# Two-layer transformer forward pass with softmax attention and mixture-of-experts feed-forward

A Trainium2 kernel in raw Bass, and a series of changes to it. Each change is traced through the code, then its result is given.

The kernel runs phase by phase, each phase with its own SBUF and PSUM tensors and its own semaphores, and `start` raises most semaphores to `FIRST` so that `count(n)` means n events. In `attention_phase`, 16 heads of 8 blocks give 128 steps, and each block has 32 units: the tensor engine forms a unit of scores in `A`, the vector engine reduces it to a maximum in `PM`, and the negated block maxima go to `neg`. GpSimd splits `neg` into three bf16 parts, `turn_shift` transposes them into `TN`, and `place_shift` on the scalar engine copies them into extra rows of `KB`. The scores are then formed again in `SB` with that shift included, exponentiated into `PR`, and multiplied with the values into `PV`. Inside the phase's block, semaphore counts order the engines: `a_done` and `a_free` for `A`, `b_done` and `b_free` for `SB`, `p_free` for `PR`, and `shift_turned` and `shift_ready` for `TN`.

## The inputs

The reference program's inputs, by name, type and shape:

~~~text
L0_attn_x: float32 [1, 4096, 256]
L0_attn_Wq: float32 [256, 256]
L0_attn_bq: float32 [256]
L0_attn_Wk: float32 [256, 256]
L0_attn_bk: float32 [256]
L0_attn_Wv: float32 [256, 256]
L0_attn_bv: float32 [256]
L0_attn_Wo: float32 [256, 256]
L0_attn_bo: float32 [256]
L0_ffn_gate_w: float32 [2, 256]
L0_ffn_w1: float32 [2, 256, 1024]
L0_ffn_b1: float32 [2, 1024]
L0_ffn_w2: float32 [2, 1024, 256]
L0_ffn_b2: float32 [2, 256]
L0_ffn_sw1: float32 [256, 1024]
L0_ffn_sb1: float32 [1024]
L0_ffn_sw2: float32 [1024, 256]
L0_ffn_sb2: float32 [256]
L1_attn_w_qkv: float32 [768, 256]
L1_attn_b_qkv: float32 [768]
L1_attn_w_g1: float32 [16, 256]
L1_attn_b_g1: float32 [16]
L1_attn_w_g2: float32 [256, 16]
L1_attn_b_g2: float32 [256]
L1_attn_w_out: float32 [256, 256]
L1_attn_b_out: float32 [256]
L1_attn_ln_g: float32 [256]
L1_attn_ln_b: float32 [256]
L1_ffn_router_w: float32 [256, 64]
L1_ffn_router_b: float32 [64]
L1_ffn_w1: float32 [64, 256, 64]
L1_ffn_b1: float32 [64, 64]
L1_ffn_w2: float32 [64, 64, 256]
L1_ffn_b2: float32 [64, 256]
L1_ffn_sw1: float32 [2, 256, 512]
L1_ffn_sb1: float32 [2, 512]
L1_ffn_sw2: float32 [2, 512, 256]
L1_ffn_sb2: float32 [2, 256]
~~~

## The kernel

This version passes the check below. Parts that the changes do not touch are left out, as marked.

~~~python
from contextlib import ExitStack
import concourse.bass as bass
from concourse import mybir
F32 = mybir.dt.float32
F32R = mybir.dt.float32r
BF16 = mybir.dt.bfloat16
ALU = mybir.AluOpType
ACT = mybir.ActivationFunctionType
AX = mybir.AxisListType
P = 128
D = 256
KC = D // P
T = 4096
TB = 512
NB = T // TB
TT = TB // P
HEADS = 16
HD = D // HEADS
EPS = 1e-5
def ds(i, n):
    return bass.ds(i * n, n)
def alone(eng, passed):
    eng.sem_inc(passed, 1)
def feature_major(ap):
    return ap.rearrange("(k p) n -> p k n", p=P)
def column(ap):
    return ap.rearrange("(c p) -> p c", p=P)
def product3(nc, out, w, x, first, last):
    nc.tensor.matmul(out, w[0], x[0], start=first, stop=False)
    nc.tensor.matmul(out, w[0], x[1], start=False, stop=False)
    return nc.tensor.matmul(out, w[1], x[0], start=False, stop=last)
def project3(nc, out, w, x, cols, first=True, last=True):
    for k in range(KC):
        mm = product3(nc, out, [v[:, k, cols] for v in w], [v[:, k, :] for v in x],
                      first and k == 0, last and k == KC - 1)
    return mm
class PhaseSemaphores:
    def __init__(self, nc, phase):
        self.nc, self.phase, self.held, self.from_zero = nc, phase, [], []
    def __call__(self, name, from_zero=False):
        self.held.append(self.nc.alloc_semaphore(f"{self.phase}_{name}"))
        if from_zero:
            self.from_zero.append(len(self.held) - 1)
        return self.held[-1]
    def start(self):
        for n, s in enumerate(self.held):
            if n not in self.from_zero:
                self.nc.gpsimd.sem_inc(s, FIRST)
        self.nc.all_engine_barrier()
    def __enter__(self):
        return self
    def __exit__(self, *_):
        self.nc.clear_and_free_semaphores(self.held)
        self.nc.all_engine_barrier()
FIRST = 1
def count(events):
    return events + FIRST
class LayerNorm:
    def __init__(self, name, nc, sb, sem, ones, xT, x_ready, mean_ps, var_ps):
# ... lines 60 to 117 left out
NATURAL = [("L0_attn_Wq", 2), ("L0_attn_Wk", 2), ("L0_attn_Wv", 2), ("L0_attn_Wo", 2),
           ("L1_attn_w_qkv", 6), ("L1_attn_w_out", 2)]
CHUNKS = sum(n for _, n in NATURAL)
def chunk_of(name):
    at = 0
    for n, c in NATURAL:
        if n == name:
            return at * P
        at += c
def setup_phase(nc, d, K):
    with ExitStack() as ctx:
        sb = lambda n, s, t: ctx.enter_context(nc.sbuf_tensor(n, s, t))
# ... lines 130 to 133 left out
        ps = ctx.enter_context(nc.psum_tensor("setup_ps", [P, 4, TB], F32))
# ... lines 135 to 138 left out
        GROUPS = CHUNKS // 2
        LOADS = len(NATURAL) + 2
        with nc.Block() as block:
            @block.sync
            def _(sp):
                at = 0
                for name, c in NATURAL:
                    sp.dma_start(natural[:, at:at + c, :],
                                 d[name].rearrange("(c p) n -> p c n", p=P)).then_inc(loaded, 16)
                    at += c
                sp.dma_start(g1_nat[:, :], d["L1_attn_w_g1"]).then_inc(loaded, 16)
                sp.dma_start(g2_nat[:, :, :],
                             d["L1_attn_w_g2"].rearrange("(k p) n -> p k n", p=P)).then_inc(loaded, 16)
            @block.gpsimd
            def _(pool):
                nc.gpsimd.memset(ident[:, :], 0.0).then_inc(zeroed, 1)
                nc.gpsimd.memset(K["ones"][:, :], 1.0 / D).then_inc(consts, 1)
                nc.gpsimd.memset(K["eps"][:, :], EPS).then_inc(consts, 1)
                pool.wait_ge(zeroed, 1)
                nc.gpsimd.affine_select(out=ident[:, :], in_=ident[:, :], compare_op=ALU.not_equal,
                                        fill=1.0, base=0, pattern=[[-1, P]],
                                        channel_multiplier=1).then_inc(consts, 1)
            @block.tensor
            def _(pe):
                pe.wait_ge(consts, 3)
                pe.wait_ge(loaded, 16 * LOADS)
                for g in range(GROUPS):
                    if g >= 4:
                        pe.wait_ge(lo_done, g - 3)
                    for c in range(2):
                        for k in range(KC):
                            mm = nc.tensor.transpose(
                                ps[:, g % 4, k * D + c * P:k * D + (c + 1) * P],
                                natural[:, 2 * g + c, k * P:(k + 1) * P], ident[:, :])
                    mm.then_inc(turned, 1)
                pe.wait_ge(lo_done, GROUPS)
                for k in range(KC):
                    nc.tensor.transpose(ps[:, 0, k * HD:(k + 1) * HD], g1_nat[:, k * P:(k + 1) * P],
                                        ident[0:HD, 0:HD])
                for k in range(KC):
                    mm = nc.tensor.transpose(ps[0:HD, 1, k * P:(k + 1) * P], g2_nat[:, k, :],
                                             ident[:, :])
                mm.then_inc(turned, 1)
            @block.scalar
            def _(act):
                act.wait_ge(consts, 3)
                nc.scalar.copy(K["ident_b"][:, :], ident[:, :]).then_inc(ident_b, 1)
                for g in range(GROUPS):
                    act.wait_ge(turned, g + 1)
                    nc.scalar.copy(wt_hi[:, :, g * D:(g + 1) * D],
                                   ps[:, g % 4, :].rearrange("p (k n) -> p k n", k=KC)).then_inc(hi_done, 1)
                act.wait_ge(turned, GROUPS + 1)
                nc.scalar.copy(K["g1_hi"][:, :, :],
                               ps[:, 0, 0:KC * HD].rearrange("p (k n) -> p k n", k=KC)).then_inc(hi_done, 1)
                nc.scalar.copy(K["g2_hi"][:, :], ps[0:HD, 1, 0:D]).then_inc(hi_done, 1)
            @block.vector
            def _(dve):
                for g in range(GROUPS):
                    dve.wait_ge(hi_done, g + 1)
                    nc.vector.tensor_tensor(
                        wt_lo[:, :, g * D:(g + 1) * D], ps[:, g % 4, :].rearrange("p (k n) -> p k n", k=KC),
                        wt_hi[:, :, g * D:(g + 1) * D].bitcast(F32), ALU.subtract).then_inc(lo_done, 1)
                dve.wait_ge(hi_done, GROUPS + 2)
                nc.vector.tensor_tensor(
                    K["g1_lo"][:, :, :], ps[:, 0, 0:KC * HD].rearrange("p (k n) -> p k n", k=KC),
                    K["g1_hi"][:, :, :].bitcast(F32), ALU.subtract)
                nc.vector.tensor_tensor(K["g2_lo"][:, :], ps[0:HD, 1, 0:D],
                                        K["g2_hi"][:, :].bitcast(F32), ALU.subtract)
PARTS = 3
def qkv0_phase(nc, d, K, V_all):
    with ExitStack() as ctx:
        sb = lambda n, s, t: ctx.enter_context(nc.sbuf_tensor(n, s, t))
        sem = ctx.enter_context(PhaseSemaphores(nc, "qkv0"))
        ps = lambda n, s: ctx.enter_context(nc.psum_tensor(n, s, F32))
# ... lines 213 to 218 left out
        v_bias = sb("v_bias", [P, D], F32)
        turn_ps, ln_ps = ps("turn_ps", [P, KC, TB]), ps("ln_ps", [P, 2, TB])
        qk_ps, v_ps = ps("qk_ps", [P, 2, TB]), ps("v_ps", [P, 2, TB])
        passed = sem("passed")
        x_loaded, bias_loaded, turned, xT_ready = sem("x_loaded"), sem("bias_loaded"), sem("turned0"), sem("xT_ready")
# ... lines 224 to 227 left out
        WQK = [(K["wt_hi"], K["wt_lo"])]
# ... lines 229 to 232 left out
        with nc.Block() as block:
            @block.sync
            def _(sp):
# ... lines 236 to 238 left out
                with sp.Fori(0, NB) as i:
# ... lines 240 to 243 left out
                    for c in range(4):
                        sp.wait_ge(low_ready, count(i * 4 + c + 1))
                        alone(sp, passed)
                        dst = d["QS"] if c < 2 else d["KS"]
                        sp.dma_start(
                            dst.rearrange("j (k p) n -> p k j n", p=P)[:, c % 2, :, ds(i, TB)],
# ... lines 250 to 253 left out
            def _(pe):
                with pe.Fori(0, NB) as i:
# ... lines 256 to 264 left out
                    for c in range(4):
                        if c < 2:
                            pe.wait_ge(rest_ready, count(4 * i + c))
                        else:
                            pe.wait_ge(rest_ready, count(4 * i + c - 1))
                        if c == 0:
# ... lines 271 to 284 left out
            def _(act):
                act.wait_ge(bias_loaded, count(48))
                with act.Fori(0, NB) as i:
# ... lines 288 to 292 left out
                    for c in range(4):
                        act.wait_ge(qk_done, count(4 * i + c + 1))
                        if c < 2:
                            act.wait_ge(rest_ready, count(4 * i))
                            act.wait_ge(qk_stored, count(64 * i))
                        else:
                            act.wait_ge(rest_ready, count(4 * i + c - 1))
                        bias = qk_bias[:, c:c + 1]
# ... lines 301 to 313 left out
                        nc.vector.tensor_tensor(rest[:, c % 2, :], full[:, c % 2, :], parts[:, c, 0, :],
                                                ALU.subtract).then_inc(rest_ready, 1)
                        dve.wait_ge(mid_ready, count(4 * i + c + 1))
                        nc.vector.tensor_tensor(parts[:, c, 2, :], rest[:, c % 2, :], parts[:, c, 1, :],
                                                ALU.subtract).then_inc(low_ready, 1)
                    for t in range(TT // 2):
                        dve.wait_ge(v_done, count(2 * i + t + 1))
                        nc.vector.tensor_tensor(
                            V_all[:, bass.ds(i * TT + 2 * t, 2), :],
                            v_ps[:, t, :].rearrange("p (a n) -> p a n", a=2),
                            v_bias[:, :].unsqueeze(1).to_broadcast([P, 2, D]), ALU.add).then_inc(v_ready, 1)
MC = T // P
QUADS = MC // 4
STACK = 6 * HD
ROWS = STACK + PARTS
K_PARTS = (0, 0, 0, 1, 1, 2)
Q_PARTS = (0, 1, 2, 0, 1, 0)
SCALE = 1.0 / D ** 0.5
def attention_phase(nc, d, K, V_all):
    with ExitStack() as ctx:
        sb = lambda n, s, t: ctx.enter_context(nc.sbuf_tensor(n, s, t))
        sem = ctx.enter_context(PhaseSemaphores(nc, "att"))
        ps = lambda n, s: ctx.enter_context(nc.psum_tensor(n, s, F32))
        QST = sb("QST", [P, 2, T], BF16)
        KA = sb("KA", [P, 2, TB], BF16)
        KB = sb("KB", [P, 2, TB], BF16)
        VH = sb("VH", [P, 2, MC, 2 * HD], F32)
        PR = sb("PR", [P, 4, 2, TB], F32)
        PM = sb("PM", [P, 2, TT, NB], F32)
        neg = sb("neg", [P, 2, TT], F32)
        neg_rest = sb("neg_rest", [P, TT], F32)
        NM = sb("NM", [P, TT, 4], BF16)
        OS = sb("OS", [P, 2, TB], F32)
        OG = sb("OG", [2 * HD, 3, TB], F32)
        O2 = sb("O2", [2 * HD, 3, TB], F32)
        SB = ps("SB", [P, 2, 2, TB])
        A = ps("A", [P, 2, TB])
        PV = ps("PV", [P, TB])
        TN = ps("TN", [P, TB])
        q_loaded = [sem(f"q_loaded{i}") for i in range(2)]
        ka_loaded = [sem(f"ka_loaded{i}") for i in range(2)]
        kb_loaded = [sem(f"kb_loaded{i}") for i in range(2)]
        passed = sem("passed")
        rows_set, ones_set, vh_ready = sem("rows_set"), sem("ones_set"), sem("vh_ready")
        b_done = sem("b_done")
        a_done = sem("a_done")
        b_free = sem("b_free")
        a_free = sem("a_free")
        p_free = sem("p_free")
        os_free = sem("os_free")
        AHEAD = 2
        neg_ready, neg_high, neg_left, neg_parts = (
            sem("neg_ready"), sem("neg_high"), sem("neg_left"), sem("neg_parts"))
        shift_turned, shift_ready = sem("shift_turned"), sem("shift_ready")
        pv_read, groups_moved, half_sums, o_stored = (
            sem("pv_read"), sem("groups_moved", from_zero=True), sem("half_sums"),
            sem("o_stored", from_zero=True))
        STEPS = HEADS * NB
        UNITS = TT * NB
        LOAD = 16 * len(K_PARTS)
        def in_steps(eng, body):
            with eng.Fori(0, HEADS // 2) as pair:
                for hp in range(2):
                    with eng.Fori(0, NB // 2 - 1) as two:
                        for par in range(2):
                            body(pair * NB + two + hp * (NB // 2), pair, hp, None, par)
                    for nb in (NB - 2, NB - 1):
                        body(pair * NB + (hp * NB + nb) // 2, pair, hp, nb, nb % 2)
        sem.start()
        with nc.Block() as block:
            @block.sync
            def _(sp):
# ... lines 386 to 389 left out
                def load_k(dst, par, head, nb, signal):
                    load_stack(dst[:, par, :], "KS", K_PARTS, head, slice(nb * TB, (nb + 1) * TB),
                               signal[par])
                def head_loads(h, hp, following):
                    for nb in range(NB):
                        t = h * NB + nb
                        sp.wait_ge(b_done, count(t * (2 * QUADS)))
                        load_k(KB, (nb + 1) % 2, h if nb + 1 < NB else following, (nb + 1) % NB, kb_loaded)
                        sp.wait_ge(a_done, count((t + 1) * UNITS))
                        load_k(KA, nb % 2, h if nb + 2 < NB else following, (nb + 2) % NB, ka_loaded)
                        if nb == 0:
                            load_stack(QST[:, 1 - hp, :], "QS", Q_PARTS, following, slice(0, T),
                                       q_loaded[1 - hp])
                load_k(KA, 0, 0, 0, ka_loaded)
                load_stack(QST[:, 0, :], "QS", Q_PARTS, 0, slice(0, T), q_loaded[0])
                load_k(KA, 1, 0, 1, ka_loaded)
                load_k(KB, 0, 0, 0, kb_loaded)
                with sp.Fori(0, HEADS // 2 - 1) as pair:
                    for hp in range(2):
                        head_loads(pair * 2 + hp, hp, pair * 2 + (hp + 1))
                head_loads(HEADS - 2, 0, HEADS - 1)
                head_loads(HEADS - 1, 1, 0)
            @block.tensor
            def _(pe):
                def unit_a(block, u, par, slot):
                    i, j = divmod(u, NB)
                    pe.wait_ge(a_free, count(block * UNITS + (u + 1)))
                    nc.tensor.matmul(A[:, u % 2, :], KA[0:STACK, par, i * P:(i + 1) * P],
                                     QST[0:STACK, slot, j * TB:(j + 1) * TB],
                                     start=True, stop=True).then_inc(a_done, 1)
                def chunk_b(step, m, par, slot):
                    pair, e = divmod(m, 2)
                    if e == 0:
                        pe.wait_ge(b_free, count(step * (2 * QUADS) + (pair + 1)))
                    mm = nc.tensor.matmul(SB[:, pair % 2, e, :], QST[0:ROWS, slot, m * P:(m + 1) * P],
                                          KB[0:ROWS, par, :], start=True, stop=True)
                    if e == 1:
                        mm.then_inc(b_done, 1)
                def values(step, q, slot):
                    if q == 0:
                        pe.wait_ge(pv_read, count(step))
                    pe.wait_ge(b_free, count(step * (2 * QUADS) + (AHEAD + 2 * q + 2)))
                    for r in range(4):
                        m = 4 * q + r
                        mm = nc.tensor.matmul(PV[32 * r:32 * r + 32, :], VH[:, slot, m, :],
                                              PR[:, m // 2 % 4, r % 2, :],
                                              start=(q == 0), stop=(q == QUADS - 1))
                    mm.then_inc(p_free, 1)
                def turn_shift(block):
                    pe.wait_ge(neg_parts, count(block + 1))
                    pe.wait_ge(shift_ready, count(block))
                    for i in range(TT):
                        mm = nc.tensor.matmul(TN[STACK:ROWS, i * P:(i + 1) * P], NM[:, i, 0:PARTS],
                                              K["ident_b"][:, :], start=True, stop=True)
                    mm.then_inc(shift_turned, 1)
                def step(half, pair, hp, nb, par):
                    t = half * 2 + par
                    for q in range(1, QUADS + 1):
                        a_block, a_par = (t + 1, 1 - par) if q < 6 else (t + 2, par)
                        a_next = nb == NB - 1 or (nb == NB - 2 and q >= 6)
                        a_slot = 1 - hp if a_next else hp
                        if q == 6:
                            pe.wait_ge(ka_loaded[par], count((half + 2) * LOAD))
                            if nb == NB - 2:
                                pe.wait_ge(q_loaded[1 - hp], count((pair + (hp + 1)) * LOAD))
                        b_next = q == QUADS
                        if b_next:
                            pe.wait_ge(kb_loaded[1 - par], count((half + (par + 1)) * LOAD))
                            pe.wait_ge(shift_ready, count(t + 2))
                        for r in range(4):
                            chunk_b(t + 1 if b_next else t, 4 * (q % QUADS) + r,
                                    1 - par if b_next else par, 1 - hp if b_next and nb == NB - 1 else hp)
                            unit_a(a_block, 4 * ((q + 2) % QUADS) + r, a_par, a_slot)
                        if q == 1:
                            pe.wait_ge(vh_ready, count(pair * 2 + (hp + 1)))
                        values(t, q - 1, hp)
                        if q == 6:
                            turn_shift(t + 1)
                pe.wait_ge(rows_set, count(1))
                pe.wait_ge(q_loaded[0], count(LOAD))
                pe.wait_ge(ka_loaded[0], count(LOAD))
                for u in range(UNITS):
                    unit_a(0, u, 0, 0)
                pe.wait_ge(ka_loaded[1], count(LOAD))
                for u in range(8):
                    unit_a(1, u, 1, 0)
                turn_shift(0)
                pe.wait_ge(kb_loaded[0], count(LOAD))
                pe.wait_ge(shift_ready, count(1))
                for r in range(4):
                    chunk_b(0, r, 0, 0)
                    unit_a(1, 8 + r, 1, 0)
                in_steps(pe, step)
            @block.scalar
            def _(act):
                def exp_pair(step, pair):
                    if pair % 2 == 0:
                        act.wait_ge(p_free, count(step * QUADS + (pair // 2 + 1)))
                    act.wait_ge(b_done, count(step * (2 * QUADS) + (pair + 1)))
                    nc.scalar.activation(PR[:, pair % 4, :, :], SB[:, pair % 2, :, :], ACT.Exp,
                                         scale=SCALE).then_inc(b_free, 1)
                def place_shift(block, par):
                    act.wait_ge(shift_turned, count(block + 1))
                    nc.scalar.copy(KB[STACK:ROWS, par, :], TN[STACK:ROWS, :]).then_inc(shift_ready, 1)
                def step(half, pair, hp, nb, par):
                    t = half * 2 + par
                    for q in range(1, QUADS):
                        exp_pair(t, 2 * q)
                        if q == QUADS - 1:
                            place_shift(t + 1, 1 - par)
                        exp_pair(t, 2 * q + 1)
                    exp_pair(t + 1, 0)
                    exp_pair(t + 1, 1)
                    act.wait_ge(p_free, count((t + 1) * QUADS + AHEAD))
                    act.wait_ge(os_free, count(t + 1))
                    nc.scalar.copy(OS[:, par, :], PV[:, :]).then_inc(pv_read, 1)
                act.sem_inc(b_free, AHEAD)
                place_shift(0, 0)
                exp_pair(0, 0)
                exp_pair(0, 1)
                in_steps(act, step)
            @block.vector
            def _(dve):
                def unit_max(block, u, par):
                    dve.wait_ge(a_done, count(block * UNITS + (u + 1)))
                    i, j = divmod(u, NB)
                    nc.vector.tensor_reduce(PM[:, par, i, j:j + 1], A[:, u % 2, :], AX.X,
                                            ALU.max).then_inc(a_free, 1)
                def block_max(block, par):
                    for u in range(UNITS):
                        unit_max(block, u, par)
                    dve.wait_ge(a_free, count((block + 1) * UNITS + AHEAD))
                    nc.vector.tensor_reduce(neg[:, par, :], PM[:, par, :, :], AX.X, ALU.max,
                                            negate=True).then_inc(neg_ready, 1)
                nc.vector.memset(QST[STACK:ROWS, :, :], 1.0).then_inc(rows_set, 1)
                dve.sem_inc(a_free, AHEAD)
                with dve.Fori(0, STEPS // 2) as two:
                    for par in range(2):
                        block_max(two * 2 + par, par)
                block_max(STEPS, 0)
                for u in range(12):
                    unit_max(STEPS + 1, u, 1)
            @block.gpsimd
            def _(pool):
                def values_of(head, slot):
                    nc.gpsimd.tensor_copy(VH[:, slot, :, 0:HD],
                                          V_all[:, :, bass.ds(head * HD, HD)]).then_inc(vh_ready, 1)
                def shift_parts(block, par):
                    pool.wait_ge(neg_ready, count(block + 1))
                    pool.wait_ge(shift_turned, count(block))
                    alone(pool, passed)
                    nc.gpsimd.tensor_copy(NM[:, :, 0], neg[:, par, :]).then_inc(neg_high, 1)
                    pool.wait_ge(neg_high, count(block * 2 + 1))
                    nc.gpsimd.tensor_tensor(neg_rest[:, :], neg[:, par, :], NM[:, :, 0],
# ... lines 544 to 548 left out
                    nc.gpsimd.tensor_tensor(NM[:, :, 2], neg_rest[:, :], NM[:, :, 1],
                                            ALU.subtract).then_inc(neg_parts, 1)
                def step(t, h, hp, nb, par, block_of_head, next_head):
                    shift_parts(t + 1, 1 - par)
                    if next_head is not None:
                        pool.wait_ge(p_free, count(h * (NB * QUADS) + AHEAD))
                        alone(pool, passed)
                        values_of(next_head, 1 - hp)
                    pool.wait_ge(pv_read, count(t + 1))
                    pool.wait_ge(os_free, count(t + AHEAD))
                    alone(pool, passed)
                    for g in range(3):
# ... lines 561 to 568 left out
                    nc.gpsimd.tensor_tensor(O2[:, 2, :], O2[:, 0, :], O2[:, 1, :],
                                            ALU.add).then_inc(os_free, 1)
                    pool.wait_ge(os_free, count(t + 1 + AHEAD))
                    alone(pool, passed)
                    cols = bass.ds(block_of_head * TB, TB)
# ... lines 574 to 576 left out
                    pool.wait_ge(o_stored, (t + 1) * 32)
                pool.sem_inc(p_free, AHEAD)
                pool.sem_inc(os_free, AHEAD)
                nc.gpsimd.memset(VH[:, :, :, HD:2 * HD], 1.0).then_inc(ones_set, 1)
                pool.wait_ge(ones_set, count(1))
                values_of(0, 0)
                shift_parts(0, 0)
                with pool.Fori(0, HEADS // 2 - 1) as pair:
                    for hp in range(2):
                        for nb in range(NB):
                            step(pair * (2 * NB) + (hp * NB + nb), pair * 2 + hp, hp, None, nb % 2, nb,
                                 pair * 2 + (hp + 1) if nb == 0 else None)
                for hp in range(2):
                    h = HEADS - 2 + hp
                    for nb in range(NB):
                        step(h * NB + nb, h, hp, None, nb % 2, nb, h + 1 if nb == 0 and hp == 0 else None)
def cut_weights(nc, name, items, width):
    with ExitStack() as ctx:
        raw = ctx.enter_context(nc.sbuf_tensor(f"{name}_raw", [P, 2, width], F32))
# ... lines 596 to 598 left out
        def staged(n, like):
            a, b = like.shape[1], like.shape[2]
            return raw[0:like.shape[0], n % 2, 0:a * b].rearrange("p (a b) -> p a b", a=a)
        with nc.Block() as block:
            @block.sync
            def _(sp):
                for n, (src, hi, lo) in enumerate(items):
                    if n >= 2:
                        sp.wait_ge(lo_done, n - 1)
                    sp.dma_start(staged(n, hi), src).then_inc(loaded[n % 2], 16)
            @block.scalar
            def _(act):
                for n, (src, hi, lo) in enumerate(items):
                    act.wait_ge(loaded[n % 2], 16 * (n // 2 + 1))
                    nc.scalar.copy(hi, staged(n, hi)).then_inc(hi_done, 1)
            @block.vector
            def _(dve):
                for n, (src, hi, lo) in enumerate(items):
                    dve.wait_ge(hi_done, n + 1)
                    nc.vector.tensor_tensor(lo, staged(n, hi), hi.bitcast(F32),
                                            ALU.subtract).then_inc(lo_done, 1)
HID = 1024
HC = HID // P
EXPERTS0 = 3
def ffn0_phase(nc, d, K):
    with ExitStack() as wctx:
        wsb = lambda n, s, t: wctx.enter_context(nc.sbuf_tensor(n, s, t))
# ... lines 626 to 634 left out
def ffn0_blocks(nc, d, K, w1, w2):
    with ExitStack() as ctx:
        sb = lambda n, s, t: ctx.enter_context(nc.sbuf_tensor(n, s, t))
        sem = ctx.enter_context(PhaseSemaphores(nc, "ffn0"))
        ps = lambda n, s: ctx.enter_context(nc.psum_tensor(n, s, F32))
# ... lines 640 to 650 left out
        gate = [sb(f"gate_{p}", [P, KC, P], F32R) for p in ("hi", "lo")]
        proj_ps, ln_ps = ps("proj_ps", [P, KC, TB]), ps("f0_ln_ps", [P, 2, TB])
        h_ps, y_ps = ps("h_ps", [P, 2, TB]), ps("y_ps", [P, KC, TB])
        (consts, diffed, num_loaded, x_loaded, rden, o_full, o_hi, o_lo, proj_done, x1_ready, gate_done,
         masks, h_done, full_ready, hi_ready, lo_ready, y_used, y_done, x2_ready, x2_stored) = (
# ... lines 656 to 661 left out
        C = EXPERTS0 * HC
        CONST_LOADS = 16 * 9
        sem.start()
        with nc.Block() as block:
# ... lines 666 to 688 left out
            def _(pe):
                def hidden(i, c):
                    e = c // HC
                    x = (ln.hi, ln.lo) if e == 0 else masked[e - 1]
                    if c == HC:
                        pe.wait_ge(masks, count(4 * (i + 1)))
                    pe.wait_ge(hi_ready, count(C * i + c - 1)) if c else pe.wait_ge(hi_ready, count(C * i))
                    project3(nc, h_ps[:, c % 2, :], [w[:, e, :, :] for w in w1], x,
                             slice(c % HC * P, (c % HC + 1) * P)).then_inc(h_done, 1)
# ... lines 698 to 722 left out
            def _(act):
# ... lines 724 to 727 left out
                with act.Fori(0, NB) as i:
# ... lines 729 to 731 left out
                    for c in range(C):
                        act.wait_ge(h_done, count(C * i + c + 1))
                        if c == 0:
                            act.wait_ge(y_used, count(C * i))
                        elif c >= 2:
                            act.wait_ge(y_used, count(C * i + c - 1))
                        nc.scalar.activation(h_full[:, c % 2, :], h_ps[:, c % 2, :], ACT.Relu,
# ... lines 739 to 790 left out
def qkv1_phase(nc, d, K, R):
    with ExitStack() as ctx:
        sb = lambda n, s, t: ctx.enter_context(nc.sbuf_tensor(n, s, t))
        sem = ctx.enter_context(PhaseSemaphores(nc, "qkv1"))
        ps = lambda n, s: ctx.enter_context(nc.psum_tensor(n, s, F32))
# ... lines 796 to 799 left out
        v_bias = sb("p1_v_bias", [P, D], F32)
        ln_ps, qk_ps, v_ps, g_ps = (ps(n, [P, 2, TB]) for n in ("p1_ln_ps", "p1_qk_ps", "p1_v_ps", "p1_g_ps"))
        (consts, x_loaded, qk_done, qk_ready, gh_done, gh_full_ready, gh_hi_ready, gh_lo_ready, g_done,
         g_ready, v_done, v_ready) = (sem(n) for n in (
# ... lines 804 to 809 left out
        with nc.Block() as block:
            @block.sync
            def _(sp):
                def col(dst, src):
                    sp.dma_start(dst, src, allow_slow_non_contiguous=True).then_inc(consts, 16)
                col(qk_bias[:, :], column(d["L1_attn_b_qkv"][0:2 * D]))
                col(g1_bias[:, :], d["L1_attn_b_g1"].rearrange("(p c) -> p c", c=1))
                col(g2_bias[:, :], column(d["L1_attn_b_g2"]))
                sp.dma_start(v_bias[:, :], d["L1_attn_b_qkv"][2 * D:3 * D].partition_broadcast(P)).then_inc(consts, 16)
                with sp.Fori(0, NB) as i:
                    sp.wait_ge(ln.centred, count(i))
                    sp.dma_start(x2[:, :, :], feature_major(d["X2T"])[:, :, ds(i, TB)]).then_inc(x_ready, 16)
# ... lines 822 to 850 left out
            def _(act):
                act.wait_ge(consts, count(64))
                with act.Fori(0, NB) as i:
# ... lines 854 to 860 left out
                    for c in range(4):
                        act.wait_ge(qk_done, count(4 * i + c + 1))
                        dst = R["Q1"] if c < 2 else R["K1"]
                        nc.scalar.activation(dst[:, c % 2, ds(i, TB)], qk_ps[:, c % 2, :],
                                             ACT.Silu if c < 2 else ACT.Identity,
                                             bias=qk_bias[:, c:c + 1]).then_inc(qk_ready, 1)
                    for c in range(KC):
# ... lines 868 to 871 left out
            def _(dve):
                dve.wait_ge(consts, count(64))
                with dve.Fori(0, NB) as i:
                    ln.vector(dve, i)
                    dve.wait_ge(gh_hi_ready, count(i + 1))
                    nc.vector.tensor_tensor(gh[1][:, :], gh_full[:, :], gh[0][:, :].bitcast(F32),
                                            ALU.subtract).then_inc(gh_lo_ready, 1)
                    for t in range(TT // 2):
                        dve.wait_ge(v_done, count(2 * i + t + 1))
                        nc.vector.tensor_tensor(
                            R["V1"][:, bass.ds(i * TT + 2 * t, 2), :],
                            v_ps[:, t, :].rearrange("p (a n) -> p a n", a=2),
                            v_bias[:, :].unsqueeze(1).to_broadcast([P, 2, D]), ALU.add).then_inc(v_ready, 1)
def kv1_phase(nc, d, K, R):
    with ExitStack() as ctx:
        sb = lambda n, s, t: ctx.enter_context(nc.sbuf_tensor(n, s, t))
        sem = ctx.enter_context(PhaseSemaphores(nc, "kv1"))
        ps = lambda n, s: ctx.enter_context(nc.psum_tensor(n, s, F32))
# ... lines 890 to 892 left out
        kv_full = sb("kv_full", [P, KC, P], F32)
        turn_ps, kv_ps = ps("k_turn_ps", [P, 2, TB]), ps("kv_ps", [P, KC, TB])
        copied_even = sem("copied_even")
        mask_set, max_ready, exp_ready, turned, copied_odd, kv_done, r_ready, full_ready, hi_ready = (
            sem(n) for n in ("mask", "max", "exp", "turned", "copied_odd", "done", "r", "full", "hi"))
        PAIRS = MC // 2
        with nc.Block() as block:
            @block.gpsimd
            def _(pool):
                view = mask[:, :].rearrange("p (b j) -> p b j", j=HD)
                nc.gpsimd.memset(mask[:, :], 1.0).then_inc(mask_set, 1)
                pool.wait_ge(mask_set, 1)
                nc.gpsimd.affine_select(out=view, in_=view, compare_op=ALU.is_ge, fill=0.0, base=0,
                                        pattern=[[-HD, P // HD], [0, HD]],
                                        channel_multiplier=1).then_inc(mask_set, 1)
                pool.wait_ge(mask_set, 2)
                nc.gpsimd.affine_select(out=view, in_=view, compare_op=ALU.is_ge, fill=0.0, base=HD - 1,
                                        pattern=[[HD, P // HD], [0, HD]],
                                        channel_multiplier=-1).then_inc(mask_set, 1)
            @block.vector
            def _(dve):
                for k in range(KC):
                    nc.vector.tensor_reduce(neg_max[:, k:k + 1], R["K1"][:, k, :], AX.X, ALU.max,
                                            negate=True).then_inc(max_ready, 1)
                for m in range(1, PAIRS, 2):
# ... lines 918 to 934 left out
            def _(act):
                for k in range(KC):
                    act.wait_ge(max_ready, k + 1)
                    nc.scalar.activation(R["K1"][:, k, :], R["K1"][:, k, :], ACT.Exp,
                                         bias=neg_max[:, k:k + 1],
                                         accum_out=total[:, k:k + 1]).then_inc(exp_ready, 1)
                for m in range(0, PAIRS, 2):
                    act.wait_ge(turned, m + 1)
                    nc.scalar.copy(k_tok[:, 2 * m:2 * m + 2, :],
                                   turn_ps[:, 0, :].rearrange("p (a n) -> p a n", a=2)
                                   ).then_inc(copied_even, 1)
                act.wait_ge(full_ready, KC)
                nc.scalar.copy(R["kv"][0][:, :, :], kv_full[:, :, :]).then_inc(hi_ready, 1)
# ... lines 948 to 967 left out
def out1_phase(nc, d, K, R):
    with ExitStack() as ctx:
        sb = lambda n, s, t: ctx.enter_context(nc.sbuf_tensor(n, s, t))
        sem = ctx.enter_context(PhaseSemaphores(nc, "out1"))
        ps = lambda n, s: ctx.enter_context(nc.psum_tensor(n, s, F32))
# ... lines 973 to 985 left out
            def _(sp):
                for dst, name in ((gain, "L1_attn_ln_g"), (offset, "L1_attn_ln_b"), (bias, "L1_attn_b_out")):
                    sp.dma_start(dst[:, :], column(d[name]), allow_slow_non_contiguous=True).then_inc(consts, 16)
                with sp.Fori(0, NB) as i:
                    sp.wait_ge(x3_ready, count(i))
                    sp.dma_start(x2[:, :, :], feature_major(d["X2T"])[:, :, ds(i, TB)]).then_inc(x_loaded, 16)
                    sp.wait_ge(x3_ready, count(i + 1))
                    sp.dma_start(feature_major(d["X3T"])[:, :, ds(i, TB)], x3[:, :, :]).then_inc(x3_stored, 16)
                sp.wait_ge(x3_stored, count(16 * NB))
            @block.tensor
            def _(pe):
                with pe.Fori(0, NB) as i:
                    pe.wait_ge(q_lo, count(i + 1))
                    pe.wait_ge(o_ready, count(i))
                    for k in range(KC):
                        mm = product3(nc, att_ps[:, k, :], [w[:, k, :] for w in R["kv"]],
                                      [v[:, k, :] for v in q], True, True)
                    mm.then_inc(att_done, 1)
                    ln.tensor(pe, i)
                    pe.wait_ge(ln.lo_ready, count(i + 1))
                    pe.wait_ge(x3_ready, count(i))
                    for n in range(KC):
                        mm = project3(nc, out_ps[:, n, :], (K["wt_hi"], K["wt_lo"]), (ln.hi, ln.lo),
                                      slice(wout + n * P, wout + (n + 1) * P))
                    mm.then_inc(out_done, 1)
            @block.scalar
            def _(act):
                act.wait_ge(consts, count(48))
                with act.Fori(0, NB) as i:
                    act.wait_ge(att_done, count(i))
                    nc.scalar.copy(q[0][:, :, :], R["Q1"][:, :, ds(i, TB)]).then_inc(q_hi, 1)
                    act.wait_ge(att_done, count(i + 1))
                    nc.scalar.copy(o[:, :, :], att_ps[:, :, :]).then_inc(o_ready, 1)
                    ln.scalar_std(act, i, K["eps"])
                    act.wait_ge(ln.normed, count(i + 1))
                    for k in range(KC):
                        nc.scalar.activation(ln.xc[:, k, :], ln.xn[:, k, :], ACT.Identity,
                                             bias=offset[:, k:k + 1], scale=gain[:, k:k + 1]).then_inc(affine, 1)
                    act.wait_ge(gated, count(i + 1))
                    nc.scalar.copy(ln.hi[:, :, :], ln.xn[:, :, :]).then_inc(ln.hi_ready, 1)
# ... lines 1026 to 1046 left out
E = 64
TOP = 8
EH = 64
PAIRS = E * EH // P
SH = 1024
SC = SH // P
def moe_phase(nc, d, K):
    with ExitStack() as wctx:
        wsb = lambda n, s, t: wctx.enter_context(nc.sbuf_tensor(n, s, t))
# ... lines 1056 to 1064 left out
        G = 16
# ... lines 1066 to 1084 left out
def moe_blocks(nc, d, K, w1, w2, s1, s2, rw):
    with ExitStack() as ctx:
        sb = lambda n, s, t: ctx.enter_context(nc.sbuf_tensor(n, s, t))
        sem = ctx.enter_context(PhaseSemaphores(nc, "moe"))
        ps = lambda n, s: ctx.enter_context(nc.psum_tensor(n, s, F32))
# ... lines 1090 to 1116 left out
        C = SC + PAIRS
        sem.start()
        with nc.Block() as block:
            @block.sync
            def _(sp):
                def col(dst, src):
                    sp.dma_start(dst, src, allow_slow_non_contiguous=True).then_inc(consts, 16)
                sp.dma_start(r_bias[:, :], d["L1_ffn_router_b"].partition_broadcast(P)).then_inc(consts, 16)
                col(b1[:, :], column(d["L1_ffn_b1"].rearrange("e h -> (e h)")))
                col(s_b1[:, :], column(d["L1_ffn_sb1"].rearrange("e h -> (e h)")))
                for s in range(2):
                    col(s_b2[:, s, :], column(d["L1_ffn_sb2"][s]))
                    sp.dma_start(b2_raw[s * E:(s + 1) * E, :], d["L1_ffn_b2"]).then_inc(consts, 16)
                with sp.Fori(0, NB) as i:
                    sp.wait_ge(x4_ready, count(i))
                    sp.dma_start(x3[:, :, :], feature_major(d["X3T"])[:, :, ds(i, TB)]).then_inc(x_ready, 16)
                    sp.wait_ge(out_ready, count(2 * (i + 1)))
                    sp.dma_start(out_dram[:, ds(i, TT), :], out_tok).then_inc(out_stored, 16)
                sp.wait_ge(out_stored, count(16 * NB))
# ... lines 1136 to 1249 left out
            def _(dve):
# ... lines 1251 to 1255 left out
                with dve.Fori(0, NB) as i:
# ... lines 1257 to 1262 left out
                    dve.wait_ge(logit_ready, count(i + 1))
                    nc.vector.tensor_reduce(row_max[:, :], logits[:, :, :], AX.X, ALU.max).then_inc(max_ready, 1)
                    dve.wait_ge(max_ready, count(i + 1))
                    nc.vector.tensor_tensor(logits[:, :, :], logits[:, :, :],
# ... lines 1267 to 1274 left out
                    for t in range(TT):
                        nc.vector.match_replace(dropped[:, t, :], best[:, t, :], logits[:, t, :],
                                                0.0).then_inc(drop_ready, 1)
                    nc.vector.tensor_reduce(row_sum[:, :], best[:, :, :], AX.X, ALU.add).then_inc(sum_ready, 1)
                    dve.wait_ge(sum_ready, count(i + 1))
                    nc.vector.reciprocal(row_sum[:, :], row_sum[:, :]).then_inc(r_ready, 1)
# ... lines 1281 to 1313 left out
def scratch(nc):
    t = lambda n, s, dt: nc.dram_tensor(n, s, dt).ap()
# ... lines 1316 to 1318 left out
def program(nc, d):
    d = {**d, **scratch(nc)}
    with ExitStack() as ctx:
        sb = lambda n, s, t: ctx.enter_context(nc.sbuf_tensor(n, s, t))
        K = {"ident": sb("ident", [P, P], F32), "ident_b": sb("ident_b", [P, P], BF16),
             "ones": sb("ones", [P, P], F32), "eps": sb("eps", [P, 1], F32)}
        with ExitStack() as weights:
            wsb = lambda n, s: weights.enter_context(nc.sbuf_tensor(n, s, F32R))
# ... lines 1327 to 1330 left out
            with ExitStack() as att:
                V_all = att.enter_context(nc.sbuf_tensor("V_all", [P, MC, D], F32))
# ... lines 1333 to 1335 left out
            with ExitStack() as layer1:
                rsb = lambda n, s, t: layer1.enter_context(nc.sbuf_tensor(n, s, t))
                R = {n: rsb(n, [P, KC, T], F32) for n in ("Q1", "K1", "G1")}
# ... lines 1339 to 1344 left out
def kernel(**inputs):
# ... lines 1346 to 1350 left out
    for name, value in inputs.items():
        a = np.ascontiguousarray(value)
        arrays[f"in_{name}"] = a
        d[name] = nc.dram_tensor(f"in_{name}", a.shape, mybir.dt.from_np(a.dtype), kind="ExternalInput").ap()
    d["out"] = nc.dram_tensor("out_0", (1, T, D), F32, kind="ExternalOutput").ap()
# ... lines 1356 to 1359 left out
~~~

## The check

Each version is built for the chip and then run in the instruction-level simulator with its race detector on. The run must end, and the outputs must be finite and agree with the reference within bounds. A version can fail by a data race (a PSUM bank conflict among them), a semaphore race, a deadlock, NaN or inf, wrong values, a read of memory that it has not written, or a refusal by the build. The simulator fills memory that was never written with NaN and refuses most reads of bytes that still belong to an earlier tile.

## Change 1, to the kernel above

~~~diff
--- before.py
+++ after.py
@@ -329,6 +329,10 @@
 K_PARTS = (0, 0, 0, 1, 1, 2)
 Q_PARTS = (0, 1, 2, 0, 1, 0)
 SCALE = 1.0 / D ** 0.5
+A_BANKS = 3
+TURN_SLOT = 24
+def a_slot(u):
+    return u - 12 if u >= 12 else u + TURN_SLOT - 4 + (u >= 4)
 def attention_phase(nc, d, K, V_all):
     with ExitStack() as ctx:
         sb = lambda n, s, t: ctx.enter_context(nc.sbuf_tensor(n, s, t))
@@ -347,9 +351,9 @@
         OG = sb("OG", [2 * HD, 3, TB], F32)
         O2 = sb("O2", [2 * HD, 3, TB], F32)
         SB = ps("SB", [P, 2, 2, TB])
-        A = ps("A", [P, 2, TB])
+        A = ps("A", [P, A_BANKS, TB])
         PV = ps("PV", [P, TB])
-        TN = ps("TN", [P, TB])
+        TN = A[:, TURN_SLOT % A_BANKS, :]
         q_loaded = [sem(f"q_loaded{i}") for i in range(2)]
         ka_loaded = [sem(f"ka_loaded{i}") for i in range(2)]
         kb_loaded = [sem(f"kb_loaded{i}") for i in range(2)]
@@ -413,8 +417,14 @@
             def _(pe):
                 def unit_a(block, u, par, slot):
                     i, j = divmod(u, NB)
-                    pe.wait_ge(a_free, count(block * UNITS + (u + 1)))
-                    nc.tensor.matmul(A[:, u % 2, :], KA[0:STACK, par, i * P:(i + 1) * P],
+                    before = a_slot(u) - TURN_SLOT
+                    if before == A_BANKS:
+                        pe.wait_ge(shift_ready, count(block))
+                    elif 0 < before < A_BANKS:
+                        pe.wait_ge(a_free, count(block * UNITS + (u + 2)))
+                    else:
+                        pe.wait_ge(a_free, count(block * UNITS + (u + 1)))
+                    nc.tensor.matmul(A[:, a_slot(u) % A_BANKS, :], KA[0:STACK, par, i * P:(i + 1) * P],
                                      QST[0:STACK, slot, j * TB:(j + 1) * TB],
                                      start=True, stop=True).then_inc(a_done, 1)
                 def chunk_b(step, m, par, slot):
@@ -437,7 +447,7 @@
                     mm.then_inc(p_free, 1)
                 def turn_shift(block):
                     pe.wait_ge(neg_parts, count(block + 1))
-                    pe.wait_ge(shift_ready, count(block))
+                    pe.wait_ge(a_free, count((block + 1) * UNITS + (2 + A_BANKS)))
                     for i in range(TT):
                         mm = nc.tensor.matmul(TN[STACK:ROWS, i * P:(i + 1) * P], NM[:, i, 0:PARTS],
                                               K["ident_b"][:, :], start=True, stop=True)
@@ -462,18 +472,20 @@
                             unit_a(a_block, 4 * ((q + 2) % QUADS) + r, a_par, a_slot)
                         if q == 1:
                             pe.wait_ge(vh_ready, count(pair * 2 + (hp + 1)))
-                        values(t, q - 1, hp)
                         if q == 6:
                             turn_shift(t + 1)
+                        values(t, q - 1, hp)
                 pe.wait_ge(rows_set, count(1))
                 pe.wait_ge(q_loaded[0], count(LOAD))
                 pe.wait_ge(ka_loaded[0], count(LOAD))
                 for u in range(UNITS):
                     unit_a(0, u, 0, 0)
                 pe.wait_ge(ka_loaded[1], count(LOAD))
-                for u in range(8):
+                for u in range(4):
                     unit_a(1, u, 1, 0)
                 turn_shift(0)
+                for u in range(4, 8):
+                    unit_a(1, u, 1, 0)
                 pe.wait_ge(kb_loaded[0], count(LOAD))
                 pe.wait_ge(shift_ready, count(1))
                 for r in range(4):
@@ -494,9 +506,9 @@
                 def step(half, pair, hp, nb, par):
                     t = half * 2 + par
                     for q in range(1, QUADS):
-                        exp_pair(t, 2 * q)
                         if q == QUADS - 1:
                             place_shift(t + 1, 1 - par)
+                        exp_pair(t, 2 * q)
                         exp_pair(t, 2 * q + 1)
                     exp_pair(t + 1, 0)
                     exp_pair(t + 1, 1)
@@ -513,16 +525,16 @@
                 def unit_max(block, u, par):
                     dve.wait_ge(a_done, count(block * UNITS + (u + 1)))
                     i, j = divmod(u, NB)
-                    nc.vector.tensor_reduce(PM[:, par, i, j:j + 1], A[:, u % 2, :], AX.X,
+                    nc.vector.tensor_reduce(PM[:, par, i, j:j + 1], A[:, a_slot(u) % A_BANKS, :], AX.X,
                                             ALU.max).then_inc(a_free, 1)
                 def block_max(block, par):
                     for u in range(UNITS):
                         unit_max(block, u, par)
-                    dve.wait_ge(a_free, count((block + 1) * UNITS + AHEAD))
+                    dve.wait_ge(a_free, count((block + 1) * UNITS + A_BANKS))
                     nc.vector.tensor_reduce(neg[:, par, :], PM[:, par, :, :], AX.X, ALU.max,
                                             negate=True).then_inc(neg_ready, 1)
                 nc.vector.memset(QST[STACK:ROWS, :, :], 1.0).then_inc(rows_set, 1)
-                dve.sem_inc(a_free, AHEAD)
+                dve.sem_inc(a_free, A_BANKS)
                 with dve.Fori(0, STEPS // 2) as two:
                     for par in range(2):
                         block_max(two * 2 + par, par)
~~~

The change gives `A` three banks that `a_slot` assigns, places `TN` in one of them at `TURN_SLOT`, resets the `a_free` waits, and moves `turn_shift` and `place_shift` earlier. Two things are to be checked: whether each matmul into a bank of `A`, `turn_shift` included, waits for the last read of that bank's previous contents, and whether the reordered waits among the engines form no cycle.

One round on the tensor engine has 33 slots: units 12 to 31 take 0 to 19, units 0 to 3 take 20 to 23, `turn_shift` takes 24, units 4 to 11 take 25 to 32. As 33 is a multiple of three, each slot reuses the bank of the slot three before. `a_free` reads 4 plus finished reduces, so `u + 1` asks for units through `u - 3`, and `u + 2` gives units 4 and 5 their predecessors 2 and 3. Unit 6 succeeds `TN` and awaits its copy; in block 0 it succeeds unit 1, covered by unit 5's wait. `turn_shift` replaces unit 1 and needs reduces 0 and 1. Every bank is read before it is rewritten.

`turn_shift(t + 1)` needs block `t + 1` and two units of block `t + 2`, all issued earlier. `place_shift(t + 1)` follows exponentials 12 and 13, which need `values(t, 4)` and the chunks of `q == 6`, also earlier. `values(t, 5)` needs exponentials through 11, and unit 6 needs only that copy. No wait closes a circle.

Verdict: it passes the check.

Result: the version passed the check.

## Change 2, on top of change 1

~~~diff
--- before.py
+++ after.py
@@ -530,11 +530,11 @@
                 def block_max(block, par):
                     for u in range(UNITS):
                         unit_max(block, u, par)
-                    dve.wait_ge(a_free, count((block + 1) * UNITS + A_BANKS))
+                    dve.wait_ge(a_free, count((block + 1) * UNITS + AHEAD))
                     nc.vector.tensor_reduce(neg[:, par, :], PM[:, par, :, :], AX.X, ALU.max,
                                             negate=True).then_inc(neg_ready, 1)
                 nc.vector.memset(QST[STACK:ROWS, :, :], 1.0).then_inc(rows_set, 1)
-                dve.sem_inc(a_free, A_BANKS)
+                dve.sem_inc(a_free, AHEAD)
                 with dve.Fori(0, STEPS // 2) as two:
                     for par in range(2):
                         block_max(two * 2 + par, par)
~~~

The change starts `a_free` with `AHEAD` credits instead of `A_BANKS` and adjusts the wait in `block_max` to match, leaving the tensor engine's waits as they are. Two things are to be checked: whether every `a_free` count awaited in `unit_a` and `turn_shift` can be reached from matmuls already issued, and whether the wait in `block_max` covers all `UNITS` writes of `PM`.

`a_free` now reads 3 plus finished reduces, from `FIRST` and two credits. In `unit_a` the ordinary wait, `count(block * UNITS + (u + 1))`, therefore asks for every unit up to `u - 2`, and the `u + 2` form for units 4 and 5 asks for every unit up to `u - 1`. All of these are issued before the waiting matmul, and their reduces need only `a_done` and the vector engine's own earlier work. `turn_shift` asks for `(block + 1) * 32 + 3` reduces, units 0 to 2 of the next block, and units 0 to 3 stand before it both in the prologue and at `q == 6`. Every count is reachable. Each also covers the last reader of its bank: unit `u - 3` in general, `u - 2` for units 4 and 5, and unit 1 for `TN`.

`block_max` waits for `count((block + 1) * UNITS + AHEAD)`, one more than `(block + 1) * 32 + 2`. With 3 as the base, that is reached only after `(block + 1) * 32` reduces, so all 32 columns of `PM` for the block are written before the final reduce reads them.

Verdict: it passes the check.

Result: the version passed the check.

## Change 3, to the kernel above

~~~diff
--- before.py
+++ after.py
@@ -471,9 +471,11 @@
                 for u in range(UNITS):
                     unit_a(0, u, 0, 0)
                 pe.wait_ge(ka_loaded[1], count(LOAD))
-                for u in range(8):
+                for u in range(4):
                     unit_a(1, u, 1, 0)
                 turn_shift(0)
+                for u in range(4, 8):
+                    unit_a(1, u, 1, 0)
                 pe.wait_ge(kb_loaded[0], count(LOAD))
                 pe.wait_ge(shift_ready, count(1))
                 for r in range(4):
~~~

The change splits the prologue loop over the first eight units of block 1, so that `turn_shift(0)` is issued after four of them and the other four follow. Two things are to be checked: whether `neg_parts` for block 0 can arrive without units 4 to 7 of block 1, and whether the `a_free` counts still order those units' writes after the reads of `A`.

`neg_parts` for block 0 comes from `shift_parts(0, 0)`, which waits for `neg_ready` at `count(1)` and for `shift_turned` at `count(0)`, already true. `neg_ready` follows `block_max(0, 0)`, which needs `a_done` for the 32 units of block 0, all issued in the loop above. The other wait of `turn_shift(0)`, `shift_ready` at `count(0)`, is met from the start. Units 4 to 7 of block 1 feed block 1's maxima and nothing here, so `turn_shift(0)` completes without them. The scalar engine's first wait is the one in `place_shift(0, 0)`, so `shift_ready` at `count(1)` also arrives.

`A` has two banks and `a_free` reads 3 plus finished reduces. For units 4 to 7 of block 1, `count(32 + u + 1)` asks for `32 + u - 1` reduces, through unit `u - 2`, the last occupant of bank `u % 2`. The vector engine reduces the units of block 1 in order right after block 0, and unit `u - 2` is issued before unit `u`, so the counts come. `TN` is a PSUM tensor of its own, so `turn_shift(0)` touches no bank of `A`, and the order of the units is unchanged.

Verdict: it passes the check.

Result: the version passed the check.
